# Reordering of the start-up phase: ring job order, query-key product, weight splits by halves, first normalisation and gate choice

A Trainium2 kernel in raw Bass, reviewed for correctness before it was run.

## The reference

~~~python
import numpy as np
import jax
import jax.numpy as jnp
def _softmax(x, axis=-1):
    return jax.nn.softmax(x, axis=axis)
def _gelu(x):
    return jax.nn.gelu(x, approximate=True)
def _silu(x):
    return jax.nn.silu(x)
def _sigmoid(x):
    return jax.nn.sigmoid(x)
def _layernorm(x, axis=-1, eps=1e-05):
    m = jnp.mean(x, axis=axis, keepdims=True)
    v = jnp.var(x, axis=axis, keepdims=True)
    return (x - m) / jnp.sqrt(v + eps)
def _scatter_add(tgt, idx, src, axis=0):
    return tgt.at[idx].add(src)
def _segment_sum(src, seg, n):
    return jax.ops.segment_sum(src, seg, n)
kernel_name = 'mk_prb_d1_jaxref_r4_de97dd'
def setup_inputs(seed: int=0):
    np.random.seed(seed)
    _w = jnp.asarray
    def _L0_attn_setup():
        import jax, jax.numpy as jnp
        import numpy as np
        D_IN = 256
        D_OUT = 256
        key = jax.random.key(seed)
        kx, kq, kk, kv = jax.random.split(key, 4)
        B, S = (4, 512)
        scale = 1.0 / np.sqrt(D_IN)
        return {'x': jax.random.normal(kx, (B, S, D_IN), dtype=jnp.float32), 'Wq': jax.random.normal(kq, (D_IN, D_OUT), dtype=jnp.float32) * scale, 'Wk': jax.random.normal(kk, (D_IN, D_OUT), dtype=jnp.float32) * scale, 'Wv': jax.random.normal(kv, (D_IN, D_OUT), dtype=jnp.float32) * scale}
    _L0_attn_in = _L0_attn_setup()
    def _L0_ffn_setup():
        import jax, jax.numpy as jnp
        import numpy as np
        DMODEL = 256
        N_EXPERTS = 16
        EXPERT_SIZE = 64
        K = 4
        key = jax.random.key(seed)
        k1, k2, k3, k4 = jax.random.split(key, 4)
        std_sel = 1.0 / np.sqrt(DMODEL)
        std_val = 1.0 / np.sqrt(N_EXPERTS * EXPERT_SIZE)
        return {'x': jax.random.normal(k1, (4, 512, DMODEL), dtype=jnp.float32), 'expert_sel': jax.random.normal(k2, (N_EXPERTS, DMODEL), dtype=jnp.float32) * std_sel, 'keys': jax.random.normal(k3, (N_EXPERTS, DMODEL, EXPERT_SIZE), dtype=jnp.float32) * std_sel, 'values': jax.random.normal(k4, (N_EXPERTS, EXPERT_SIZE, DMODEL), dtype=jnp.float32) * std_val, 'route_scale': jnp.ones((1,), dtype=jnp.float32)}
    _L0_ffn_in = _L0_ffn_setup()
    _d = {'L0_attn_x': _L0_attn_in['x'], 'L0_attn_Wq': _L0_attn_in['Wq'], 'L0_attn_Wk': _L0_attn_in['Wk'], 'L0_attn_Wv': _L0_attn_in['Wv'], 'L0_ffn_expert_sel': _L0_ffn_in['expert_sel'], 'L0_ffn_keys': _L0_ffn_in['keys'], 'L0_ffn_values': _L0_ffn_in['values'], 'L0_ffn_route_scale': _L0_ffn_in['route_scale']}
    _x0 = _d['L0_attn_x']
    _d['L0_attn_x'] = jax.random.normal(jax.random.fold_in(jax.random.key(seed), 1), (16, 1024, 256), dtype=_x0.dtype)
    del _x0
    return _d
def reference(L0_attn_x, L0_attn_Wq, L0_attn_Wk, L0_attn_Wv, L0_ffn_expert_sel, L0_ffn_keys, L0_ffn_values, L0_ffn_route_scale):
    def _L0_attn_ref(x, Wq, Wk, Wv):
        import jax, jax.numpy as jnp
        import numpy as np
        D_IN = 256
        D_OUT = 256
        q = jnp.einsum('bsd,de->bse', x, Wq)
        k = jnp.einsum('bsd,de->bse', x, Wk)
        v = jnp.einsum('bsd,de->bse', x, Wv)
        S = x.shape[1]
        d_k = k.shape[-1]
        scores = jnp.einsum('bqe,bke->bqk', q, k) / jnp.sqrt(jnp.float32(d_k))
        causal = jnp.tril(jnp.ones((S, S), dtype=bool))
        scores = jnp.where(causal, scores, -jnp.inf)
        weights = jax.nn.softmax(scores, axis=-1)
        return jnp.einsum('bqk,bke->bqe', weights, v)
    def _L0_ffn_ref(x, expert_sel, keys, values, route_scale):
        import jax, jax.numpy as jnp
        import numpy as np
        DMODEL = 256
        N_EXPERTS = 16
        EXPERT_SIZE = 64
        K = 4
        sel_logits = jnp.einsum('btd,ed->bte', x, expert_sel)
        sel_probs = jax.nn.sigmoid(sel_logits)
        _, sel_index = jax.lax.top_k(sel_probs, K)
        sel_val = jnp.take_along_axis(sel_probs, sel_index, axis=-1)
        sel_val = sel_val / jnp.clip(sel_val.sum(-1, keepdims=True), 1e-09)
        sel_val = sel_val * route_scale
        scores_all = jax.nn.relu(jnp.einsum('btd,edh->bteh', x, keys))
        values_all = jnp.einsum('bteh,ehv->btev', scores_all, values)
        sel_idx_exp = sel_index[..., None]
        selected = jnp.take_along_axis(values_all, sel_idx_exp, axis=2)
        out = (selected * sel_val[..., None]).sum(axis=2)
        return out
    x = L0_attn_x
    xn = _layernorm(x, axis=-1)
    x = x + _L0_attn_ref(xn, L0_attn_Wq, L0_attn_Wk, L0_attn_Wv) + _L0_ffn_ref(xn, L0_ffn_expert_sel, L0_ffn_keys, L0_ffn_values, L0_ffn_route_scale)
    return x
_drawn_inputs = setup_inputs
def setup_inputs(seed=0):
    import zlib
    import numpy as np
    out = dict(_drawn_inputs(seed))
    spreads = {}
    factors = {}
    for name, (base, spread) in spreads.items():
        noise = np.random.default_rng([zlib.crc32(name.encode()), seed]).standard_normal(out[name].shape)
        drawn = base * np.exp(spread * noise) if base else spread * noise
        out[name] = jnp.asarray(drawn.astype(out[name].dtype))
    for name, factor in factors.items():
        out[name] = (out[name] * factor).astype(out[name].dtype)
    return out
~~~

## The kernel before

This version passed the check below.

~~~python
from contextlib import ExitStack
import concourse.bass as bass
from concourse import mybir
P = 128
F32 = mybir.dt.float32
F32R = mybir.dt.float32r
ALU = mybir.AluOpType
ACT = mybir.ActivationFunctionType
AX = mybir.AxisListType
NB, S, D = 16, 1024, 256
NE, ES, TOPK = 16, 64, 4
HID = NE * ES
DC = D // P
NT = S // P
HC = HID // P
BLK = 256
NBLK = S // BLK
UPB = HC // 2
NU = NBLK * UPB
VW = D + NE
EPS = 1e-5
BIG = 3.0e38
def ring_jobs(prep, rest):
    jobs = []
    for i in range(NT):
        if prep:
            jobs += [("T", j) for j in T_AT.get(i, [])]
        jobs += [("PT", i, j) for j in range(i // 4 + 1)]
    return jobs + [s for s in rest if s[0] in "VQG"]
STATS_AT = {1: [0, 1], 2: [2, 3], 3: [4, 5], 4: [6, 7]}
NORM_AT = {4: [0, 1], 5: [2, 3, 4], 6: [5, 6, 7]}
T_AT = {4: [0], 5: [1], 6: [2], 7: [3]}
TAIL = [("V", t) for t in range(NT)]
TAIL += [("U", 9), ("Q", 0), ("U", 10), ("Q", 1), ("U", 11), ("U", 12), ("Q", 2), ("G",), ("U", 13),
         ("U", 14), ("U", 15), ("Q", 3)]
CHOOSE_AT = (9, 10, 11, 12)
HALF = NT // 2
EARLY = 6
TAIL_LAST = [("U", u) for u in range(9, NU)]
START_JOBS = [("T", 0), ("T", 1), ("V", 0), ("V", 1), ("T", 2), ("V", 2), ("V", 3), ("T", 3), ("V", 4),
              ("V", 5), ("V", 6), ("V", 7), ("Q", 0), ("Q", 1), ("Q", 2), ("G",), ("Q", 3)]
JOBS = ring_jobs(True, TAIL)
JOBS_LAST = ring_jobs(False, TAIL_LAST)
N0, N1 = len(START_JOBS), len(JOBS)
AFTER_Q1 = N1 - 1 - JOBS.index(("Q", 1))
assert AFTER_Q1 == N0 - 1 - START_JOBS.index(("Q", 1))
def ring_banks(jobs):
    banks, need, attn, rest = [], [], 0, 0
    for job in jobs:
        if job[0] in "VQG" or jobs is START_JOBS:
            banks.append(0 if job == ("Q", 3) else (2, 3, 0, 1)[rest % 4])
            rest += 1
        else:
            banks.append(attn % 2)
            attn += 1
        before = [n for n, b in enumerate(banks[:-1]) if b == banks[-1]]
        need.append(before[-1] + 1 if before else None)
    return banks, need
UPDATES = [("attn", 0), ("attn", 1), ("attn", 2), ("moe", 0), ("attn", 3), ("attn", 4), ("attn", 5),
           ("attn", 6), ("moe", 1), ("attn", 7), ("moe", 2), ("moe", 3)]
NUPD = len(UPDATES)
class Period:
    def __init__(self, turn, half, last=False):
        self.turn, self.half, self.last = turn, half, last
        self.par = half
        self.looped = not isinstance(turn, int)
        self.jobs = JOBS_LAST if last else JOBS
        self.tail = TAIL_LAST if last else TAIL
    def at(self, each, more):
        return self.turn * (2 * each) + (each * self.half + more)
    def row(self, ahead=0):
        return self.at(1, ahead)
    def bank(self, job):
        return ring_banks(self.jobs)[0][self.jobs.index(job)]
    def filled(self, job):
        return self.at(N1, N0 + self.jobs.index(job) + 1)
    def rounded(self, job):
        return self.at(N1 - 1, N0 - 1 + self.index_no_gate(job) + 1)
    def index_no_gate(self, job):
        return [j for j in self.jobs if j[0] != "G"].index(job)
    def reusable(self, job):
        return self.at(N1, N0 + (ring_banks(self.jobs)[1][self.jobs.index(job)] or 0))
    def update(self, u):
        return self.at(NUPD, 1 + UPDATES.index(u) + 1)
class Start(Period):
    def __init__(self):
        self.turn, self.half, self.last, self.par = 0, -1, False, 1
        self.jobs, self.tail = START_JOBS, []
    def at(self, each, more):
        return each * self.half + more
    def filled(self, job):
        return self.jobs.index(job) + 1
    def rounded(self, job):
        return self.index_no_gate(job) + 1
    def reusable(self, job):
        return ring_banks(self.jobs)[1][self.jobs.index(job)]
def wait_apart(engine, sem, value, passed):
    engine.wait_ge(sem, value)
    engine.sem_inc(passed, 1)
def key_split(i):
    ext = (i + 1) * P
    return (ext, 1) if ext <= 512 else (ext // 2, 2)
def build(nc, x, wqt, wkt, wvs, keys, values, route, ident_dram, mask_dram, out):
    ctx = ExitStack()
    with ctx:
        def sb(name, shape, dt=F32):
            return ctx.enter_context(nc.sbuf_tensor(name, shape, dt))
        def psum(name, shape):
            return ctx.enter_context(nc.psum_tensor(name, shape, F32))
        def sem(name):
            return ctx.enter_context(nc.semaphore(name))
        a_hi, a_lo = (sb(f"a_{s}", [P, DC, D], F32R) for s in ("hi", "lo"))
        wv_hi, wv_lo = (sb(f"wv_{s}", [P, DC, VW], F32R) for s in ("hi", "lo"))
        up_hi, up_lo = (sb(f"up_{s}", [P, DC, HID], F32R) for s in ("hi", "lo"))
        dn_hi, dn_lo = (sb(f"dn_{s}", [P, HC, D], F32R) for s in ("hi", "lo"))
        xbuf = sb("xbuf", [P, 2, NT, D])
        xn = sb("xn", [P, NT, D])
        xt_hi, xt_lo = (sb(f"xt_{s}", [P, 2, DC, S], F32R) for s in ("hi", "lo"))
        q_hi, q_lo = (sb(f"q_{s}", [P, DC, S], F32R) for s in ("hi", "lo"))
        v_hi, v_lo = (sb(f"v_{s}", [P, NT, D], F32R) for s in ("hi", "lo"))
        prob = sb("prob", [P, S])
        pt_hi, pt_lo = (sb(f"pt_{s}", [P, NT, P], F32R) for s in ("hi", "lo"))
        hid = sb("hid", [P, 2, 2, BLK])
        h_hi, h_lo = (sb(f"h_{s}", [P, 2, 2, BLK], F32R) for s in ("hi", "lo"))
        gates = sb("gates", [P, NBLK, HC, BLK])
        ident = sb("ident", [P, P])
        mask = sb("mask", [P, P])
        stats = sb("stats", [P, NT, 6])
        meanvar = sb("meanvar", [P, NT, 2])
        vareps = sb("vareps", [P, NT])
        minus_half = sb("minus_half", [P, NT])
        rstd = sb("rstd", [P, NT])
        neg_max = sb("neg_max", [P, NT])
        row_sum = sb("row_sum", [P, NT])
        row_inv = sb("row_inv", [P, NT])
        e_logit = sb("e_logit", [P, NT, NE])
        e_plus = sb("e_plus", [P, NT, NE])
        sel_prob = sb("sel_prob", [P, NT, NE + 4])
        top8 = sb("top8", [P, NT, 8])
        others = sb("others", [P, NT, NE + 4])
        chosen = sb("chosen", [P, NT, NE])
        gate_sum = sb("gate_sum", [P, NT])
        gate_max = sb("gate_max", [P, NT])
        gate_inv = sb("gate_inv", [P, NT])
        gate_tok = sb("gate_tok", [P, NE, NT])
        gate_t = sb("gate_t", [P, P])
        route_sb = sb("route_sb", [P, 1])
        raw = gates[:].rearrange("p a b c -> p (a b c)")
        cut = [0]
        def stage(n):
            cut[0] += n
            return raw[:, cut[0] - n:cut[0]]
        wqt_raw = stage(DC * D).rearrange("p (c n) -> p c n", c=DC)
        wkt_raw = stage(DC * D).rearrange("p (c n) -> p c n", c=DC)
        a_raw = stage(DC * D)
        wvs_raw = stage(DC * VW)
        up_raw = stage(DC * HID)
        dn_raw = stage(HC * D)
        ps_s = psum("ps_s", [P, 2, 512])
        ps_ring = [psum(f"ps_ring{i}", [P, 512])[:] for i in range(2)] + [ps_s[:, i] for i in range(2)]
        ps_pv = psum("ps_pv", [P, 512])
        ps_acc = psum("ps_acc", [P, 2, D])
        ps_u = [psum(f"ps_u{i}", [P, 2, BLK]) for i in range(2)]
        gate_dram = nc.dram_tensor("gate_scratch", (NE, S), F32, kind="Internal").ap()
        x_early = sem("x_early")
        x_late = sem("x_late")
        ident_in = sem("ident_in")
        wq_in = sem("wq_in")
        wv_in = sem("wv_in")
        up_in = sem("up_in")
        dn_in = sem("dn_in")
        const_in = sem("const_in")
        consts_set = sem("consts_set")
        a_full = sem("a_full")
        a_scaled = sem("a_scaled")
        w_hi = sem("w_hi")
        w_lo = sem("w_lo")
        experts_hi = sem("experts_hi")
        experts_lo = sem("experts_lo")
        stats_done = sem("stats_done")
        aggr_done = sem("aggr_done")
        var_ready = sem("var_ready")
        rstd_ready = sem("rstd_ready")
        xn_ready = sem("xn_ready")
        ring_full = sem("ring_full")
        ring_hi = sem("ring_hi")
        ring_free = sem("ring_free")
        scores_full = sem("scores_full")
        diag_masked = sem("diag_masked")
        max_ready = sem("max_ready")
        exp_done = sem("exp_done")
        inv_ready = sem("inv_ready")
        pv_full = sem("pv_full")
        up_full = sem("up_full")
        h_ready = sem("h_ready")
        h_high = sem("h_high")
        h_low = sem("h_low")
        acc_full = sem("acc_full")
        x_updates = sem("x_updates")
        choice = sem("choice")
        gates_ready = sem("gates_ready")
        scratch_in = sem("scratch_in")
        gates_in = [sem(f"gates_in{k}") for k in range(NBLK)]
        stored = sem("stored")
        passed = sem("passed")
        N_CHOICE = 9
        rows = x.rearrange("b (t p) d -> b p t d", p=P)
        out_rows = out.rearrange("b (t p) d -> b p t d", p=P)
        def one_row(view, n):
            return view[bass.ds(n, 1)].rearrange("b p t d -> p (b t) d")
        block = ctx.enter_context(nc.Block())
        def periods(engine, body):
            with engine.Fori(0, NB // 2 - 1) as turn:
                body(Period(turn, 0))
                body(Period(turn, 1))
            body(Period(NB // 2 - 1, 0))
            body(Period(NB // 2 - 1, 1, last=True))
        @block.sync
        def _(sp):
            sp.sem_inc(stored, 1)
            def load(n, buf, tiles, into):
                sp.dma_start(xbuf[:, buf, tiles], one_row(rows, n)[:, tiles]).then_inc(into, 16)
            early, late = slice(0, EARLY), slice(EARLY, NT)
            load(0, 0, early, x_early)
            load(0, 0, late, x_late)
            sp.dma_start(ident[:], ident_dram).then_inc(ident_in, 16)
            sp.dma_start(wvs_raw.rearrange("p (c n) -> p c n", c=DC),
                         wvs.rearrange("(c p) n -> p c n", p=P)).then_inc(wv_in, 16)
            sp.dma_start(wqt_raw, wqt.rearrange("(c p) n -> p c n", p=P)).then_inc(wq_in, 16)
            sp.dma_start(wkt_raw, wkt.rearrange("(c p) n -> p c n", p=P)).then_inc(wq_in, 16)
            sp.dma_start(mask[:], mask_dram).then_inc(const_in, 16)
            sp.dma_start(route_sb[:], route.to_broadcast([P, 1])).then_inc(const_in, 16)
            sp.dma_start(up_raw.rearrange("p (c n) -> p c n", c=DC),
                         keys.rearrange("(c p) n -> p c n", p=P)).then_inc(up_in, 16)
            sp.dma_start(dn_raw.rearrange("p (c n) -> p c n", c=HC),
                         values.rearrange("(c p) n -> p c n", p=P)).then_inc(dn_in, 16)
            sp.wait_ge(var_ready, 2)
            load(1, 1, early, x_early)
            def spread_gates(q, k):
                for half in range(2):
                    src = gate_dram.rearrange("(c h) s -> h c s", h=2)[half:half + 1, :,
                                                                       k * BLK:(k + 1) * BLK]
                    sp.dma_start(gates[half * ES:(half + 1) * ES, k],
                                 src.to_broadcast([ES, HC, BLK])).then_inc(gates_in[k], 16)
            def write_gates(q):
                sp.wait_ge(ring_free, q.filled(("G",)))
                sp.dma_start(gate_dram.rearrange("e (t s) -> (e t) s", t=NT), gate_t[:]).then_inc(scratch_in, 16)
            start = Start()
            write_gates(start)
            sp.wait_ge(experts_lo, 2)
            sp.wait_ge(scratch_in, 16)
            for k in range(NBLK):
                spread_gates(start, k)
            def period(q):
                if not q.last:
                    sp.wait_ge(stored, q.at(16 * NBLK, 1))
                    load(q.row(1), 1 - q.par, late, x_late)
                def store(k):
                    wait_apart(sp, x_updates, q.update(("moe", k)), passed)
                    sp.dma_start(one_row(out_rows, q.row())[:, 2 * k:2 * k + 2],
                                 xbuf[:, q.par, 2 * k:2 * k + 2]).then_inc(stored, 16)
                for k in range(3):
                    store(k)
                if not q.last:
                    for k in range(NBLK):
                        wait_apart(sp, gates_in[k], q.at(32, 32), passed)
                    write_gates(q)
                    wait_apart(sp, scratch_in, q.at(16, 32), passed)
                    for k in range(NBLK):
                        sp.wait_ge(h_ready, q.at(NU, 2 + UPB * (k + 1)))
                        spread_gates(q, k)
                        if k == 1 and q.looped:
                            wait_apart(sp, stored, q.at(16 * NBLK, 16 * (NBLK - 1) + 1), passed)
                            load(q.row(2), q.par, early, x_early)
                store(3)
            periods(sp, period)
            sp.wait_ge(stored, 16 * NBLK * NB + 1)
        @block.gpsimd
        def _(pool):
            def inverse_deviation(q):
                for h in range(2):
                    half = slice(h * HALF, (h + 1) * HALF)
                    pool.wait_ge(var_ready, q.at(2, 2 + h + 1))
                    nc.gpsimd.tensor_tensor(rstd[:, half], vareps[:, half], minus_half[:, half],
                                            ALU.pow).then_inc(rstd_ready, 1)
            inverse_deviation(Start())
            for n, (lo, src, hi) in enumerate(((up_lo, up_raw, up_hi), (dn_lo, dn_raw, dn_hi))):
                pool.wait_ge(experts_hi, n + 1)
                nc.gpsimd.tensor_tensor(lo[:].rearrange("p a b -> p (a b)"), src,
                                        hi[:].rearrange("p a b -> p (a b)").bitcast(F32),
                                        ALU.subtract).then_inc(experts_lo, 1)
            periods(pool, lambda q: None if q.last else inverse_deviation(q))
        @block.scalar
        def _(act):
            act.sem_inc(exp_done, 1)
            def copy(to, of):
                return nc.scalar.activation(to, of, ACT.Copy)
            def round_job(q, job):
                kind, bank = job[0], ps_ring[q.bank(job)]
                to = 1 - q.par
                act.wait_ge(ring_full, q.filled(job))
                if kind == "T":
                    j = job[1]
                    ins = copy(xt_hi[:, to, :, j * BLK:(j + 1) * BLK],
                               bank.rearrange("p (c s) -> p c s", c=DC))
                elif kind == "PT":
                    i, j = job[1:]
                    n = min(4, i + 1 - 4 * j)
                    ins = copy(pt_hi[:, 4 * j:4 * j + n].rearrange("p a b -> p (a b)"), bank[:, 0:n * P])
                elif kind == "V":
                    t = job[1]
                    copy(v_hi[:, t], bank[:, 0:D])
                    ins = nc.scalar.activation(e_logit[:, t], bank[:, D:VW], ACT.Exp, scale=-1.0)
                else:
                    o, s = job[1] % 2, job[1] // 2
                    ins = copy(q_hi[:, o, s * 512:(s + 1) * 512], bank)
                ins.then_inc(ring_hi, 1)
            def round_unit(q, u):
                act.wait_ge(h_ready, q.at(NU, 2 + u + 1))
                copy(h_hi[:, u % 2], hid[:, u % 2]).then_inc(h_high, 1)
            start = Start()
            flat = lambda a: a[:].rearrange("p a b -> p (a b)")
            act.wait_ge(wv_in, 16)
            copy(flat(wv_hi), wvs_raw).then_inc(w_hi, 1)
            act.wait_ge(a_full, 1)
            nc.scalar.activation(a_raw, flat(ps_u[0]), ACT.Copy, scale=D ** -0.5).then_inc(a_scaled, 1)
            act.wait_ge(a_scaled, 1)
            copy(flat(a_hi), a_raw).then_inc(w_hi, 1)
            for job in START_JOBS:
                if job == ("V", 0):
                    act.wait_ge(up_in, 16)
                    copy(flat(up_hi), up_raw).then_inc(experts_hi, 1)
                if job == ("V", 4):
                    act.wait_ge(dn_in, 16)
                    copy(flat(dn_hi), dn_raw).then_inc(experts_hi, 1)
                if job != ("G",):
                    round_job(start, job)
            def period(q):
                for i in range(NT):
                    n, banks = key_split(i)
                    act.wait_ge(max_ready, q.at(NT, i + 1))
                    nc.scalar.activation(prob[:, 0:n * banks].rearrange("p (a b) -> p a b", a=banks),
                                         ps_s[:, 0:banks, 0:n], ACT.Exp, bias=neg_max[:, i:i + 1],
                                         accum_out=row_sum[:, i:i + 1]).then_inc(exp_done, 1)
                    round_unit(q, i)
                    if not q.last:
                        for j in T_AT.get(i, []):
                            round_job(q, ("T", j))
                    for j in range(i // 4 + 1):
                        round_job(q, ("PT", i, j))
                round_unit(q, 8)
                for s in q.tail:
                    if s[0] == "U":
                        round_unit(q, s[1])
                    elif s[0] != "G":
                        round_job(q, s)
            periods(act, period)
        @block.vector
        def _(dve):
            dve.sem_inc(h_ready, 2)
            dve.sem_inc(x_updates, 1)
            nc.vector.memset(minus_half[:], -0.5)
            nc.vector.memset(sel_prob[:, :, NE:NE + 4], -1.0).then_inc(consts_set, 1)
            def statistics(q, tiles):
                dve.wait_ge(x_early if tiles[0] < EARLY else x_late, q.at(16, 32))
                if tiles[0] < EARLY <= tiles[-1]:
                    dve.wait_ge(x_late, q.at(16, 32))
                for t in tiles:
                    nc.vector.bn_stats(stats[:, t], xbuf[:, 1 - q.par, t]).then_inc(stats_done, 1)
                for t in tiles:
                    wait_apart(dve, stats_done, q.at(NT, NT + t + 1), passed)
                    nc.vector.bn_aggr(meanvar[:, t], stats[:, t]).then_inc(aggr_done, 1)
                    if t % HALF == HALF - 1:
                        half = slice(t + 1 - HALF, t + 1)
                        dve.wait_ge(aggr_done, q.at(NT, NT + t + 1))
                        nc.vector.tensor_scalar(vareps[:, half], meanvar[:, half, 1], EPS, None,
                                                ALU.add).then_inc(var_ready, 1)
            def normalise(q, tiles):
                for t in tiles:
                    if t == tiles[0] or t == HALF:
                        dve.wait_ge(rstd_ready, q.at(2, 2 + t // HALF + 1))
                    nc.vector.tensor_scalar(xn[:, t], xbuf[:, 1 - q.par, t], meanvar[:, t, 0:1],
                                            rstd[:, t:t + 1], ALU.subtract, ALU.mult).then_inc(xn_ready, 1)
            def take_low(q, job):
                kind, bank = job[0], ps_ring[q.bank(job)]
                to = 1 - q.par
                if kind == "G":
                    dve.wait_ge(ring_full, q.filled(job))
                    if not isinstance(q, Start):
                        dve.wait_ge(scratch_in, q.at(16, 16))
                    nc.vector.tensor_copy(gate_t[:], bank[:, 0:P]).then_inc(ring_free, 1)
                    return
                dve.wait_ge(ring_hi, q.rounded(job))
                if kind == "T":
                    j = job[1]
                    at = (slice(None), to, slice(None), slice(j * BLK, (j + 1) * BLK))
                    lo, src, hi = xt_lo[at], bank.rearrange("p (c s) -> p c s", c=DC), xt_hi[at]
                elif kind == "PT":
                    i, j = job[1:]
                    n = min(4, i + 1 - 4 * j)
                    lo = pt_lo[:, 4 * j:4 * j + n].rearrange("p a b -> p (a b)")
                    hi = pt_hi[:, 4 * j:4 * j + n].rearrange("p a b -> p (a b)")
                    src = bank[:, 0:n * P]
                elif kind == "V":
                    t = job[1]
                    lo, src, hi = v_lo[:, t], bank[:, 0:D], v_hi[:, t]
                else:
                    o, s = job[1] % 2, job[1] // 2
                    at = (slice(None), o, slice(s * 512, (s + 1) * 512))
                    lo, src, hi = q_lo[at], bank, q_hi[at]
                nc.vector.tensor_tensor(lo, src, hi.bitcast(F32), ALU.subtract).then_inc(ring_free, 1)
            def gated(q, u):
                k, c = u // UPB, 2 * (u % UPB)
                dve.wait_ge(up_full, q.at(NU, u + 1))
                if u % UPB == 0:
                    dve.wait_ge(gates_in[k], q.at(32, 32))
                nc.vector.scalar_tensor_tensor(
                    out=hid[:, u % 2].rearrange("p a b -> p (a b)"),
                    in0=ps_u[u % 2][:].rearrange("p a b -> p (a b)"), scalar=0.0,
                    in1=gates[:, k, c:c + 2].rearrange("p a b -> p (a b)"),
                    op0=ALU.max, op1=ALU.mult).then_inc(h_ready, 1)
            def unit_low(q, u):
                dve.wait_ge(h_high, q.at(NU, u + 1))
                nc.vector.tensor_tensor(h_lo[:, u % 2], hid[:, u % 2], h_hi[:, u % 2].bitcast(F32),
                                        ALU.subtract).then_inc(h_low, 1)
            def add_experts(q, k):
                dve.wait_ge(acc_full, q.at(NBLK, k + 1))
                dve.wait_ge(x_updates, q.update(("moe", k)) - 1)
                xs = xbuf[:, q.par, 2 * k:2 * k + 2]
                nc.vector.tensor_tensor(xs, ps_acc[:], xs, ALU.add).then_inc(x_updates, 1)
            def add_attention(q, i):
                dve.wait_ge(exp_done, q.at(NT, 1 + i + 1))
                nc.vector.reciprocal(row_inv[:, i:i + 1], row_sum[:, i:i + 1]).then_inc(inv_ready, 1)
                dve.wait_ge(inv_ready, q.at(NT, i + 1))
                dve.wait_ge(pv_full, q.at(NT, i + 1))
                dve.wait_ge(x_updates, q.update(("attn", i)) - 1)
                xs = xbuf[:, q.par, i]
                nc.vector.scalar_tensor_tensor(out=xs, in0=ps_pv[:, 0:D], scalar=row_inv[:, i:i + 1],
                                               in1=xs, op0=ALU.mult, op1=ALU.add).then_inc(x_updates, 1)
            def row_max(q, i):
                n, banks = key_split(i)
                dve.wait_ge(scores_full, q.at(NT, i + 1))
                diag = ps_s[:, banks - 1, n - P:n]
                nc.vector.tensor_tensor(diag, diag, mask[:], ALU.min).then_inc(diag_masked, 1)
                dve.wait_ge(diag_masked, q.at(NT, i + 1))
                nc.vector.tensor_reduce(neg_max[:, i:i + 1], ps_s[:, 0:banks, 0:n], AX.XY, ALU.max,
                                        negate=True).then_inc(max_ready, 1)
            def choose(q, part):
                done = [(0, 2, 4, 5)[part]]
                def link(ins):
                    done[0] += 1
                    ins.then_inc(choice, 1)
                    wait_apart(dve, choice, q.at(N_CHOICE, N_CHOICE + done[0]), passed)
                if part == 0:
                    link(nc.vector.tensor_scalar(e_plus[:], e_logit[:], 1.0, None, ALU.add))
                    link(nc.vector.reciprocal(sel_prob[:, :, 0:NE], e_plus[:]))
                elif part == 1:
                    for t in range(NT):
                        ins = nc.vector.max(top8[:, t], sel_prob[:, t, 0:NE])
                    link(ins)
                    link(nc.vector.memset(top8[:, :, TOPK:8], -1.0))
                elif part == 2:
                    for t in range(NT):
                        ins = nc.vector.match_replace(out=others[:, t], in_to_replace=top8[:, t],
                                                      in_values=sel_prob[:, t], imm_value=0.0)
                    link(ins)
                else:
                    link(nc.vector.tensor_tensor(chosen[:], sel_prob[:, :, 0:NE], others[:, :, 0:NE],
                                                 ALU.subtract))
                    link(nc.vector.tensor_reduce(gate_sum[:], chosen[:], AX.X, ALU.add))
                    link(nc.vector.tensor_scalar(gate_max[:], gate_sum[:], 1e-9, None, ALU.max))
                    link(nc.vector.reciprocal(gate_inv[:], gate_max[:]))
                    nc.vector.scalar_tensor_tensor(
                        out=gate_tok[:].rearrange("p e t -> p t e"), in0=chosen[:],
                        scalar=route_sb[:, 0:1], in1=gate_inv[:].unsqueeze(2).to_broadcast([P, NT, NE]),
                        op0=ALU.mult, op1=ALU.mult).then_inc(gates_ready, 1)
            def weight_low(n, lo, src, hi):
                dve.wait_ge(w_hi, n)
                nc.vector.tensor_tensor(lo, src, hi.bitcast(F32), ALU.subtract).then_inc(w_lo, 1)
            start = Start()
            flat = lambda a: a[:].rearrange("p a b -> p (a b)")
            statistics(start, range(HALF))
            statistics(start, range(HALF, NT))
            weight_low(1, flat(wv_lo), wvs_raw, flat(wv_hi))
            normalise(start, range(NT))
            weight_low(2, flat(a_lo), a_raw, flat(a_hi))
            dve.wait_ge(const_in, 32)
            dve.wait_ge(consts_set, 1)
            for job in START_JOBS:
                if job == ("Q", 0):
                    choose(start, 0)
                    choose(start, 1)
                    choose(start, 2)
                if job == ("Q", 1):
                    choose(start, 3)
                take_low(start, job)
            def period(q):
                for i in range(NT):
                    if not q.last and i in NORM_AT:
                        normalise(q, NORM_AT[i])
                    row_max(q, i)
                    gated(q, i)
                    if not q.last and i in STATS_AT:
                        statistics(q, STATS_AT[i])
                    unit_low(q, i)
                    if not q.last:
                        for j in T_AT.get(i, []):
                            take_low(q, ("T", j))
                    if i == 4:
                        add_experts(q, 0)
                    if i:
                        add_attention(q, i - 1)
                    for j in range(i // 4 + 1):
                        take_low(q, ("PT", i, j))
                gated(q, 8)
                unit_low(q, 8)
                add_experts(q, 1)
                add_attention(q, 7)
                for s in q.tail:
                    if s[0] == "U":
                        gated(q, s[1])
                        if not q.last and s[1] in CHOOSE_AT:
                            choose(q, CHOOSE_AT.index(s[1]))
                        unit_low(q, s[1])
                        if s[1] == 12:
                            add_experts(q, 2)
                    else:
                        take_low(q, s)
                add_experts(q, 3)
            periods(dve, period)
        @block.tensor
        def _(pe):
            def three(out_ap, pairs):
                n = len(pairs)
                for m, (s_hi, s_lo, m_hi, m_lo) in enumerate(pairs):
                    nc.tensor.matmul(out_ap, s_hi, m_hi, start=(m == 0), stop=False)
                    nc.tensor.matmul(out_ap, s_hi, m_lo, start=False, stop=False)
                    ins = nc.tensor.matmul(out_ap, s_lo, m_hi, start=False, stop=(m == n - 1))
                return ins
            def ring(q, job):
                kind, bank = job[0], ps_ring[q.bank(job)]
                to = 1 - q.par
                if q.reusable(job) is not None:
                    pe.wait_ge(ring_free, q.reusable(job))
                if kind == "T":
                    j = job[1]
                    pe.wait_ge(xn_ready, q.at(NT, NT + 2 * j + 2))
                    for c in range(DC):
                        for t in range(2):
                            ins = nc.tensor.transpose(bank[:, c * BLK + t * P:c * BLK + (t + 1) * P],
                                                      xn[:, 2 * j + t, c * P:(c + 1) * P], ident[:])
                elif kind == "PT":
                    i, j = job[1:]
                    pe.wait_ge(exp_done, q.at(NT, 1 + i + 1))
                    for m in range(min(4, i + 1 - 4 * j)):
                        kt = 4 * j + m
                        ins = nc.tensor.transpose(bank[:, m * P:(m + 1) * P],
                                                  prob[:, kt * P:(kt + 1) * P], ident[:])
                elif kind == "V":
                    t = job[1]
                    pe.wait_ge(ring_free, q.filled(("T", t // 2)))
                    tok = slice(t * P, (t + 1) * P)
                    ins = three(bank[:, 0:VW], [(xt_hi[:, to, c, tok], xt_lo[:, to, c, tok],
                                                 wv_hi[:, c], wv_lo[:, c]) for c in range(DC)])
                elif kind == "Q":
                    o, s = job[1] % 2, job[1] // 2
                    och, tok = slice(o * P, (o + 1) * P), slice(s * 512, (s + 1) * 512)
                    ins = three(bank, [(a_hi[:, c, och], a_lo[:, c, och],
                                           xt_hi[:, to, c, tok], xt_lo[:, to, c, tok]) for c in range(DC)])
                else:
                    pe.wait_ge(gates_ready, q.at(1, 2))
                    ins = nc.tensor.transpose(bank[:, 0:P], gate_tok[:].rearrange("p e t -> p (e t)"),
                                              ident[:])
                ins.then_inc(ring_full, 1)
            def scores(q, i):
                pe.wait_ge(exp_done, q.at(NT, 1 + i))
                n, banks = key_split(i)
                qs = slice(i * P, (i + 1) * P)
                for b in range(banks):
                    ks = slice(b * n, b * n + max(n, 256))
                    ins = three(ps_s[:, b, 0:max(n, 256)],
                                [(q_hi[:, c, qs], q_lo[:, c, qs],
                                  xt_hi[:, q.par, c, ks], xt_lo[:, q.par, c, ks]) for c in range(DC)])
                ins.then_inc(scores_full, 1)
            def attend(q, i):
                pe.wait_ge(ring_free, q.filled(("PT", i, i // 4)))
                pe.wait_ge(x_updates, q.update(("attn", i - 1)) if i else q.at(NUPD, 1))
                three(ps_pv[:, 0:D], [(pt_hi[:, kt], pt_lo[:, kt], v_hi[:, kt], v_lo[:, kt])
                                      for kt in range(i + 1)]).then_inc(pv_full, 1)
            def up(q, u):
                pe.wait_ge(h_ready, q.at(NU, u + 1))
                tok = slice(u // UPB * BLK, (u // UPB + 1) * BLK)
                for m in range(2):
                    hc = 2 * (u % UPB) + m
                    hs = slice(hc * P, (hc + 1) * P)
                    ins = three(ps_u[u % 2][:, m], [(up_hi[:, c, hs], up_lo[:, c, hs],
                                                     xt_hi[:, q.par, c, tok], xt_lo[:, q.par, c, tok])
                                                    for c in range(DC)])
                ins.then_inc(up_full, 1)
            def down(q, u):
                k = u // UPB
                pe.wait_ge(h_low, q.at(NU, u + 1))
                if u % UPB == 0:
                    pe.wait_ge(x_updates, q.update(("moe", k - 1)) if k else q.at(NUPD, 1))
                for m in range(2):
                    hc = 2 * (u % UPB) + m
                    for t in range(2):
                        ts = slice(t * P, (t + 1) * P)
                        first = u % UPB == 0 and m == 0 and t == 0
                        final = u % UPB == UPB - 1 and m == 1
                        hi, lo = h_hi[:, u % 2, m, ts], h_lo[:, u % 2, m, ts]
                        nc.tensor.matmul(ps_acc[:, t], hi, dn_hi[:, hc], start=first, stop=False,
                                         skip_group_check=True)
                        nc.tensor.matmul(ps_acc[:, t], hi, dn_lo[:, hc], start=False, stop=False,
                                         skip_group_check=True)
                        ins = nc.tensor.matmul(ps_acc[:, t], lo, dn_hi[:, hc], start=False, stop=final,
                                               skip_group_check=True)
                if u % UPB == UPB - 1:
                    ins.then_inc(acc_full, 1)
            def unit(q, u):
                up(q, u)
                if u:
                    down(q, u - 1)
            pe.wait_ge(wq_in, 32)
            for o in range(DC):
                for c in range(DC):
                    ins = nc.tensor.matmul(ps_u[0][:, o], wqt_raw[:, c, o * P:(o + 1) * P],
                                           wkt_raw[:, c], start=(c == 0), stop=(c == DC - 1))
            ins.then_inc(a_full, 1)
            pe.wait_ge(ident_in, 16)
            start = Start()
            for job in START_JOBS:
                if job == ("V", 0):
                    pe.wait_ge(w_lo, 1)
                if job == ("Q", 0):
                    pe.wait_ge(w_lo, 2)
                ring(start, job)
            pe.wait_ge(experts_lo, 2)
            def period(q):
                pe.wait_ge(ring_free, q.at(N1, N0 - AFTER_Q1))
                for i in range(NT):
                    scores(q, i)
                    unit(q, i)
                    if not q.last:
                        for j in T_AT.get(i, []):
                            ring(q, ("T", j))
                    if i:
                        attend(q, i - 1)
                    for j in range(i // 4 + 1):
                        ring(q, ("PT", i, j))
                unit(q, 8)
                attend(q, 7)
                for s in q.tail:
                    if s[0] == "U":
                        unit(q, s[1])
                    else:
                        ring(q, s)
                down(q, NU - 1)
            periods(pe, period)
def kernel(**inputs):
    import numpy as np
    import concourse.bacc as bacc
    from concourse.bass_utils import run_bass_kernel_spmd
    def laid(name):
        return np.asarray(inputs[name])
    arrays = {
        "x": laid("L0_attn_x"),
        "wqt": laid("L0_attn_Wq").T,
        "wkt": laid("L0_attn_Wk").T,
        "wvs": np.concatenate([laid("L0_attn_Wv"), laid("L0_ffn_expert_sel").T], axis=1),
        "keys": laid("L0_ffn_keys").transpose(1, 0, 2).reshape(D, HID),
        "values": laid("L0_ffn_values").reshape(HID, D),
        "route": laid("L0_ffn_route_scale").reshape(1, 1),
        "ident": np.eye(P, dtype=np.float32),
        "mask": np.where(np.tri(P, dtype=bool), np.float32(BIG), np.float32(-BIG)),
    }
    arrays = {k: np.ascontiguousarray(a) for k, a in arrays.items()}
    nc = bacc.Bacc("TRN2", target_bir_lowering=False, num_devices=1)
    args = [nc.dram_tensor(f"in_{k}", a.shape, mybir.dt.from_np(a.dtype), kind="ExternalInput").ap()
            for k, a in arrays.items()]
    out = nc.dram_tensor("out_0", (NB, S, D), F32, kind="ExternalOutput").ap()
    build(nc, *args, out)
    r = run_bass_kernel_spmd(nc, [{f"in_{k}": a for k, a in arrays.items()}], core_ids=[0])
    return r.results[0]["out_0"]
~~~

## The change

The change shortens the time before the steady-state loop by interleaving the one-off weight preparation with the first row's normalise, transpose and value jobs. Transposes start once two token tiles are normalised. The query-key product moves behind the first two transposes, and the expert weights are split into high and low parts in four pieces instead of two. The input DMAs are reordered to suit, and all four parts of the first gate choice now run right after the last value job.

~~~diff
--- before.py
+++ after.py
@@ -36,10 +36,13 @@
 CHOOSE_AT = (9, 10, 11, 12)
 HALF = NT // 2
 EARLY = 6
 TAIL_LAST = [("U", u) for u in range(9, NU)]
-START_JOBS = [("T", 0), ("T", 1), ("V", 0), ("V", 1), ("T", 2), ("V", 2), ("V", 3), ("T", 3), ("V", 4),
+START_JOBS = [("T", 0), ("T", 1), ("V", 0), ("T", 2), ("V", 1), ("T", 3), ("V", 2), ("V", 3), ("V", 4),
               ("V", 5), ("V", 6), ("V", 7), ("Q", 0), ("Q", 1), ("Q", 2), ("G",), ("Q", 3)]
+A_BEFORE, A_SCALED_BEFORE, A_SPLIT_AFTER = ("V", 0), ("V", 2), ("V", 2)
+PIECES = 4
+SPLIT_BEFORE = {("V", 0): [0], ("V", 1): [1], ("V", 4): [2], ("V", 6): [3]}
 JOBS = ring_jobs(True, TAIL)
 JOBS_LAST = ring_jobs(False, TAIL_LAST)
 N0, N1 = len(START_JOBS), len(JOBS)
 AFTER_Q1 = N1 - 1 - JOBS.index(("Q", 1))
@@ -155,8 +158,14 @@
         a_raw = stage(DC * D)
         wvs_raw = stage(DC * VW)
         up_raw = stage(DC * HID)
         dn_raw = stage(HC * D)
+        def piece(n):
+            lo, hi, src = ((up_lo, up_hi, up_raw), (dn_lo, dn_hi, dn_raw))[n // 2]
+            size = src.shape[1] // 2
+            part = slice(n % 2 * size, (n % 2 + 1) * size)
+            return (lo[:].rearrange("p a b -> p (a b)")[:, part],
+                    hi[:].rearrange("p a b -> p (a b)")[:, part], src[:, part])
         ps_s = psum("ps_s", [P, 2, 512])
         ps_ring = [psum(f"ps_ring{i}", [P, 512])[:] for i in range(2)] + [ps_s[:, i] for i in range(2)]
         ps_pv = psum("ps_pv", [P, 512])
         ps_acc = psum("ps_acc", [P, 2, D])
@@ -225,14 +234,14 @@
             load(0, 0, late, x_late)
             sp.dma_start(ident[:], ident_dram).then_inc(ident_in, 16)
             sp.dma_start(wvs_raw.rearrange("p (c n) -> p c n", c=DC),
                          wvs.rearrange("(c p) n -> p c n", p=P)).then_inc(wv_in, 16)
-            sp.dma_start(wqt_raw, wqt.rearrange("(c p) n -> p c n", p=P)).then_inc(wq_in, 16)
-            sp.dma_start(wkt_raw, wkt.rearrange("(c p) n -> p c n", p=P)).then_inc(wq_in, 16)
             sp.dma_start(mask[:], mask_dram).then_inc(const_in, 16)
             sp.dma_start(route_sb[:], route.to_broadcast([P, 1])).then_inc(const_in, 16)
             sp.dma_start(up_raw.rearrange("p (c n) -> p c n", c=DC),
                          keys.rearrange("(c p) n -> p c n", p=P)).then_inc(up_in, 16)
+            sp.dma_start(wqt_raw, wqt.rearrange("(c p) n -> p c n", p=P)).then_inc(wq_in, 16)
+            sp.dma_start(wkt_raw, wkt.rearrange("(c p) n -> p c n", p=P)).then_inc(wq_in, 16)
             sp.dma_start(dn_raw.rearrange("p (c n) -> p c n", c=HC),
                          values.rearrange("(c p) n -> p c n", p=P)).then_inc(dn_in, 16)
             sp.wait_ge(var_ready, 2)
             load(1, 1, early, x_early)
@@ -246,9 +255,9 @@
                 sp.wait_ge(ring_free, q.filled(("G",)))
                 sp.dma_start(gate_dram.rearrange("e (t s) -> (e t) s", t=NT), gate_t[:]).then_inc(scratch_in, 16)
             start = Start()
             write_gates(start)
-            sp.wait_ge(experts_lo, 2)
+            sp.wait_ge(experts_lo, PIECES)
             sp.wait_ge(scratch_in, 16)
             for k in range(NBLK):
                 spread_gates(start, k)
             def period(q):
@@ -283,13 +292,12 @@
                     pool.wait_ge(var_ready, q.at(2, 2 + h + 1))
                     nc.gpsimd.tensor_tensor(rstd[:, half], vareps[:, half], minus_half[:, half],
                                             ALU.pow).then_inc(rstd_ready, 1)
             inverse_deviation(Start())
-            for n, (lo, src, hi) in enumerate(((up_lo, up_raw, up_hi), (dn_lo, dn_raw, dn_hi))):
+            for n in range(PIECES):
+                lo, hi, src = piece(n)
                 pool.wait_ge(experts_hi, n + 1)
-                nc.gpsimd.tensor_tensor(lo[:].rearrange("p a b -> p (a b)"), src,
-                                        hi[:].rearrange("p a b -> p (a b)").bitcast(F32),
-                                        ALU.subtract).then_inc(experts_lo, 1)
+                nc.gpsimd.tensor_tensor(lo, src, hi.bitcast(F32), ALU.subtract).then_inc(experts_lo, 1)
             periods(pool, lambda q: None if q.last else inverse_deviation(q))
         @block.scalar
         def _(act):
             act.sem_inc(exp_done, 1)
@@ -321,19 +329,18 @@
             start = Start()
             flat = lambda a: a[:].rearrange("p a b -> p (a b)")
             act.wait_ge(wv_in, 16)
             copy(flat(wv_hi), wvs_raw).then_inc(w_hi, 1)
-            act.wait_ge(a_full, 1)
-            nc.scalar.activation(a_raw, flat(ps_u[0]), ACT.Copy, scale=D ** -0.5).then_inc(a_scaled, 1)
-            act.wait_ge(a_scaled, 1)
-            copy(flat(a_hi), a_raw).then_inc(w_hi, 1)
             for job in START_JOBS:
-                if job == ("V", 0):
-                    act.wait_ge(up_in, 16)
-                    copy(flat(up_hi), up_raw).then_inc(experts_hi, 1)
-                if job == ("V", 4):
-                    act.wait_ge(dn_in, 16)
-                    copy(flat(dn_hi), dn_raw).then_inc(experts_hi, 1)
+                for n in SPLIT_BEFORE.get(job, []):
+                    _, hi, src = piece(n)
+                    act.wait_ge(up_in if n < 2 else dn_in, 16)
+                    copy(hi, src).then_inc(experts_hi, 1)
+                if job == A_SCALED_BEFORE:
+                    act.wait_ge(a_full, 1)
+                    nc.scalar.activation(a_raw, flat(ps_u[0]), ACT.Copy, scale=D ** -0.5).then_inc(a_scaled, 1)
+                    act.wait_ge(a_scaled, 1)
+                    copy(flat(a_hi), a_raw).then_inc(w_hi, 1)
                 if job != ("G",):
                     round_job(start, job)
             def period(q):
                 for i in range(NT):
@@ -360,14 +367,15 @@
             dve.sem_inc(h_ready, 2)
             dve.sem_inc(x_updates, 1)
             nc.vector.memset(minus_half[:], -0.5)
             nc.vector.memset(sel_prob[:, :, NE:NE + 4], -1.0).then_inc(consts_set, 1)
-            def statistics(q, tiles):
+            def measure(q, tiles):
                 dve.wait_ge(x_early if tiles[0] < EARLY else x_late, q.at(16, 32))
                 if tiles[0] < EARLY <= tiles[-1]:
                     dve.wait_ge(x_late, q.at(16, 32))
                 for t in tiles:
                     nc.vector.bn_stats(stats[:, t], xbuf[:, 1 - q.par, t]).then_inc(stats_done, 1)
+            def aggregate(q, tiles):
                 for t in tiles:
                     wait_apart(dve, stats_done, q.at(NT, NT + t + 1), passed)
                     nc.vector.bn_aggr(meanvar[:, t], stats[:, t]).then_inc(aggr_done, 1)
                     if t % HALF == HALF - 1:
@@ -478,31 +486,37 @@
                 dve.wait_ge(w_hi, n)
                 nc.vector.tensor_tensor(lo, src, hi.bitcast(F32), ALU.subtract).then_inc(w_lo, 1)
             start = Start()
             flat = lambda a: a[:].rearrange("p a b -> p (a b)")
-            statistics(start, range(HALF))
-            statistics(start, range(HALF, NT))
+            measure(start, range(HALF))
+            aggregate(start, range(HALF))
+            measure(start, range(HALF, NT))
+            normalise(start, [0, 1])
+            aggregate(start, range(HALF, NT))
+            normalise(start, [2, 3])
             weight_low(1, flat(wv_lo), wvs_raw, flat(wv_hi))
-            normalise(start, range(NT))
-            weight_low(2, flat(a_lo), a_raw, flat(a_hi))
             dve.wait_ge(const_in, 32)
             dve.wait_ge(consts_set, 1)
             for job in START_JOBS:
-                if job == ("Q", 0):
-                    choose(start, 0)
-                    choose(start, 1)
-                    choose(start, 2)
-                if job == ("Q", 1):
-                    choose(start, 3)
                 take_low(start, job)
+                if job == ("T", 0):
+                    normalise(start, [4, 5])
+                if job == ("T", 1):
+                    normalise(start, [6, 7])
+                if job == A_SPLIT_AFTER:
+                    weight_low(2, flat(a_lo), a_raw, flat(a_hi))
+                if job == ("V", 7):
+                    for part in range(4):
+                        choose(start, part)
             def period(q):
                 for i in range(NT):
                     if not q.last and i in NORM_AT:
                         normalise(q, NORM_AT[i])
                     row_max(q, i)
                     gated(q, i)
                     if not q.last and i in STATS_AT:
-                        statistics(q, STATS_AT[i])
+                        measure(q, STATS_AT[i])
+                        aggregate(q, STATS_AT[i])
                     unit_low(q, i)
                     if not q.last:
                         for j in T_AT.get(i, []):
                             take_low(q, ("T", j))
@@ -620,23 +634,26 @@
             def unit(q, u):
                 up(q, u)
                 if u:
                     down(q, u - 1)
-            pe.wait_ge(wq_in, 32)
-            for o in range(DC):
-                for c in range(DC):
-                    ins = nc.tensor.matmul(ps_u[0][:, o], wqt_raw[:, c, o * P:(o + 1) * P],
-                                           wkt_raw[:, c], start=(c == 0), stop=(c == DC - 1))
-            ins.then_inc(a_full, 1)
+            def query_key_matrix():
+                pe.wait_ge(wq_in, 32)
+                for o in range(DC):
+                    for c in range(DC):
+                        ins = nc.tensor.matmul(ps_u[0][:, o], wqt_raw[:, c, o * P:(o + 1) * P],
+                                               wkt_raw[:, c], start=(c == 0), stop=(c == DC - 1))
+                ins.then_inc(a_full, 1)
             pe.wait_ge(ident_in, 16)
             start = Start()
             for job in START_JOBS:
+                if job == A_BEFORE:
+                    query_key_matrix()
                 if job == ("V", 0):
                     pe.wait_ge(w_lo, 1)
                 if job == ("Q", 0):
                     pe.wait_ge(w_lo, 2)
                 ring(start, job)
-            pe.wait_ge(experts_lo, 2)
+            pe.wait_ge(experts_lo, PIECES)
             def period(q):
                 pe.wait_ge(ring_free, q.at(N1, N0 - AFTER_Q1))
                 for i in range(NT):
                     scores(q, i)
~~~

## The check

The check is the build for the chip, then a run in the instruction-level simulator with its race detector on. The run must end, and the outputs must be finite and agree with the reference within bounds. The ways it can end:

A. it passes
B. a data race: two accesses to the same memory (SBUF, PSUM or DRAM) that nothing orders, a PSUM bank conflict among them
C. a semaphore race: a wait that different increments can meet, or an increment or clear that is not ordered with a wait and can change what the wait sees
D. deadlock or hang: instructions wait on each other for ever, whether the build finds the cycle, the simulator stops, or the run times out
E. NaN or inf turns up in an output or on the way
F. wrong values: finite, but they differ from the reference by more than the check allows
G. a read of memory that was never written or still holds another tile's data, or an access out of bounds
H. the build refuses the kernel: no space, an operand or instruction that the hardware rules do not allow, or a check of the builder such as low-precision accumulation
I. the chip stops the program with an error

## The review, before the run

**Ring order and banks (START_JOBS).** The list still has 17 jobs, and `("Q", 1)` is still index 13. So `AFTER_Q1` is 3 on both sides of the assert, and every later period sees the same `N0`.

The new banks are T0:2, T1:3, V0:0, T2:1, V1:2, T3:3, V2:0, V3:1, V4:2, V5:3, V6:0, V7:1, Q0:2, Q1:3, Q2:0, G:1, Q3:0. The `ring_free` floors that follow are V1≥1, T3≥2, V2≥3, V3≥4, V4≥5, V5≥6, V6≥7, V7≥8, Q0≥9, Q1≥10, Q2≥11, G≥12 and Q3≥15. Each names the previous user of that bank. PE, ACT and DVE all walk the same list, so `ring_full`, `ring_hi` and `ring_free` advance in one order.

**Transposed input before use.** V jobs wait on `q.filled(("T", t // 2))`: T0 is 1, T1 is 2, T2 is 4, T3 is 6, all earlier in the list. Q0 and Q1 need T0 and T1, and Q2 and Q3 need T2 and T3. Q0's floor of 9 already covers all four.

**Deadlock, the place with the least trust.** `normalise` is now interleaved with `take_low`.
- DVE normalises tiles 0–1, aggregates 4–7, normalises 2–3, splits `wv`, then enters the job loop. `xn_ready` is 4, which is enough for T0 (2) and T1 (4).
- After `take_low(T0)` it becomes 6, and after `take_low(T1)` 8. T2 wants 6 and T3 wants 8. Neither `take_low` depends on PE passing T1.
- Normalising `[0, 1]` needs `rstd_ready` 1, which Pool gives after `var_ready` 1, before the second aggregate. `[4, 5]` needs 2, which Pool gives before it reaches any weight piece.
- PE runs `query_key_matrix()` before V0. ACT waits `a_full` only before V2, and DVE waits `w_hi` 2 only after V2. PE waits `w_lo` 2 only at Q0. There is no cycle.
- G needs `gates_ready` 1. DVE now runs all of `choose` after V7 and before taking Q0. Up to Q2, PE needs at most `ring_free` 11, which V0–V7 supply.

**ps_u[0].** PE writes it, then ACT reads it after `a_full`. The loop's first `up` would pass `h_ready` at once, since it is preset to 2. PE has by then waited `w_lo` 2, which follows `w_hi` 2 and hence ACT's read. This is safe.

**Staging overlay on `gates`.** The regions and their order are unchanged: 6176 of 8192 floats. `spread_gates(start, k)` overwrites them after `ring_free` 16, `experts_lo` 4 and `scratch_in` 16. The `a_raw` and `wvs_raw` reads by DVE precede G on DVE. The `wqt_raw` reads precede G on PE. The ACT reads of `up_raw`/`dn_raw` reach Pool through `experts_hi`, and Pool's reads reach SP through `experts_lo`.

**Pieces.** `src.shape[1] // 2` is 1024, so four disjoint halves cover both 2048-wide tensors. ACT issues pieces 0, 1, 2, 3 before V0, V1, V4, V6. Pool waits `experts_hi` n+1 in the same order. Both consumers, SP and PE, were raised to `PIECES`. Output stays F32R and `hi.bitcast(F32)` is kept.

**Statistics split.** `measure` plus `aggregate` equals the old `statistics` in the period. At the start, `stats_done` waits are 1–8, and `aggr_done` waits are 4 and 8. `normalise` reads `meanvar` only after `rstd_ready`, which follows the matching `aggr_done` wait. The first `x_early` reload still waits `var_ready` 2, after every start-up wait on `x_early`.

**Semaphore races.** `w_hi`, `w_lo`, `experts_hi` and `rstd_ready` each have one incrementing engine in order. `wq_in` and `const_in` are waited at their full 32, so DMA order does not matter. `choice` waits still run 1 to 9.

**Choice inputs.** `take_low(V7)` waits `ring_hi` 12, which is attached to the Exp write of `e_logit`. Part 3 needs `others`, linked by part 2, and `route_sb`, covered by `const_in` 32.

**Numerics and uninitialised reads.** The arithmetic is the same on the same operands. Every ring region read was written by that job. Each chain made by `three` and each query-key group starts with `start=True` and finishes before the next group in its bank.

Chances: A 93%, B 2%, C 1%, D 2%, E 0.3%, F 0.7%, G 0.3%, H 0.5%, I 0.2%.
Forecast: A.

## The result

The version passed the check.

## Which parts matter

Each of these was run through the same check:

- the change without its part at lines 229 to 250 (from `sp.dma_start(wqt_raw, wqt.rearrange("(c p) n -> p c n", p=P)).then_inc`) of the kernel before: failed with a data race ("RaceCondition: Single-core race (core 0) / WRITE(gates) without proper synchronization with prior op READ(gates) which is Pool instruction #10, but this WRITE is only synchronized with Pool instructions through #9. The current op is SDMA packets on HWDGE queue of SP (qSPDynamicHW) engines 0,1,2,3,4,5,6,7,8,9,10,11,12,13,14,15 (#16 on engine 0). / Prior Instruction I-342 :  PL TensorTensor wait:S[experts_hi]>=3 out=[dt.float32r@dn_lo_set:[[2048, 128], [1, 1024]]] in=[dt.float32@gates_set+4128:[[8192, 128], [1, 1024]], dt.float32@dn_hi_set:[[2048, 128], [1")
- the change without its part at lines 287 to 335 (from `for n, (lo, src, hi) in enumerate(((up_lo, up_raw, up_hi), (dn_lo, dn_`) of the kernel before: deadlocked ("DeadlockException: Deadlock detected! / simulate(): machine quiescent with 10 timeline(s) still parked — deadlock: /   core 0 I-1201: parked on SemWait { wait: SyncWait { sync_type: semaphore, id: 123, ant_name: Some("scores_full"), wait_mode: sem_ge_reg, wait_value: None, wait_reg: Some("DVE_tmp_1198") }, receive_overhead_ns: 7 }")
- the change without its part at lines 624 to 638 (from `pe.wait_ge(wq_in, 32)`) of the kernel before: passed the check

## Why

**The count on `experts_lo` carries the overlay.** `up_raw` and `dn_raw` are stages inside `gates`, and SP overwrites all of `gates` in `spread_gates(start, k)`. The last readers of those stages are Pool's subtractions. There are now four, each with `.then_inc(experts_lo, 1)`. SP's `sp.wait_ge(experts_lo, PIECES)` therefore waits for all four.

The first part-removal run shows what a value of 2 does. It reported "WRITE(gates) without proper synchronization with prior op READ(gates) which is Pool instruction #10, but this WRITE is only synchronized with Pool instructions through #9". The reader waits `S[experts_hi]>=3` and reads `gates_set+4128`. The stages before `dn_raw` take 512 + 512 + 512 + 544 + 2048 = 4128 floats, so this is the first half of `dn_raw`, piece 2. The first two pieces cover only `up_raw`. That part also restored the old DMA order, which was not tried alone; the race named comes from the count.

**The same count from the other side.** With the old Pool and ACT code back, Pool adds only 2 while SP and PE still ask for 4. PE's wait stands after the `START_JOBS` loop and before its first `scores`, the only place that increments `scores_full`. DVE's first such wait is in `row_max` of the first period. So DVE waits for PE, and PE for increments that Pool never makes. The printed message shows DVE on `scores_full`; PE's own parking is read from the code.

**PE's wait can be lower.** With PE's query-key product back at the front and `pe.wait_ge(experts_lo, 2)`, the check passed. Two pieces already cover `up_lo`. The `dn` matrices are first read in `down`, behind `h_low`. That follows `gated`, which waits `gates_in[k]`, and SP fills `gates_in` only after its own wait for four. PE's order for the second pair thus comes through SP.

**Normalising inside the job loop.** T2 needs `xn_ready` 6 and T3 needs 8. DVE normalises `[4, 5]` after taking T0 and `[6, 7]` after taking T1, and neither of those jobs needs the later tiles. Had both calls moved behind T2, DVE would wait for `ring_hi` of T2 while PE waited for `xn_ready` 6: a deadlock (not run).

**The query-key chain.** PE produces it before V0, ACT waits `a_full` before V2, DVE splits it after V2, and PE waits `w_lo` 2 at Q0. Producing it just before Q0 instead would hang. V6 reuses V2's bank and waits `ring_free` 7, which needs ACT past V2, and ACT would be waiting `a_full` (not run). Producing it at the front also passes the check, as the third run shows.

**Ring order.** Bank choice and `ring_free` floors are derived from `START_JOBS`, so reordering the list moves them together. The length stays 17 and `("Q", 1)` stays at index 13, so the assert and the period counts hold.

The runs do not isolate the job order, the DVE interleave or the moved `choose`. For those the full version's pass and the counting stand.

## On a chip

The pass does not show how much start-up time is saved on a chip (not run). The SBUF page of the Trainium skill says a VectorE instruction with two SBUF inputs blocks against a GpSimd instruction that reads SBUF. The `weight_low` subtractions and Pool's pieces fit that description, so any overlap between them could cost part of the gain.

## The review in hindsight

The forecast was right. The step that decided it was following the `gates` overlay to its last readers, "Pool's reads reach SP through `experts_lo`", and then checking that the count had grown with the pieces: "Both consumers, SP and PE, were raised to `PIECES`". The race and deadlock runs broke exactly that match, from the two sides.

The review put PE's and SP's waits on one footing. Only SP's value must be 4 for this check: the variant with PE at 2 passed, since `down` is already ordered through `h_low`, `gates_in` and SP. The review also placed least trust in the `normalise` interleave, which no run tested apart; the runs that failed both turned on the `experts_lo` count. Neither point affects the forecast.

## What to carry to other kernels

When one job is cut into pieces that each raise a semaphore, recount every wait on it. In the runs above, a wait left at the old value left a DMA's overwrite of staging unordered with a read of it, and a wait raised without the extra increments deadlocked. Then ask of each wait whether another chain already orders the same accesses: PE's wait could stay at 2 because a longer path through SP covered the rest.
